# Reordering the seven expert block products and moving the bookkeeping of the deferred half-row sums in a GRU plus expert-choice FFN kernel

A Trainium2 kernel in Tile, reviewed for correctness before it was run.

## The reference

~~~python
import numpy as np
import jax
import jax.numpy as jnp
def _softmax(x, axis=-1):
    return jax.nn.softmax(x, axis=axis)
def _gelu(x):
    return jax.nn.gelu(x, approximate=True)
def _silu(x):
    return jax.nn.silu(x)
def _sigmoid(x):
    return jax.nn.sigmoid(x)
def _layernorm(x, axis=-1, eps=1e-05):
    m = jnp.mean(x, axis=axis, keepdims=True)
    v = jnp.var(x, axis=axis, keepdims=True)
    return (x - m) / jnp.sqrt(v + eps)
def _scatter_add(tgt, idx, src, axis=0):
    return tgt.at[idx].add(src)
def _segment_sum(src, seg, n):
    return jax.ops.segment_sum(src, seg, n)
kernel_name = 'mk_adaln_ffn_d1_seqx_r4_50c2d7'
def setup_inputs(seed: int=0):
    np.random.seed(seed)
    _w = jnp.asarray
    def _rec_inputs():
        import jax
        import jax.numpy as jnp
        _rk = jax.random.key(seed)
        x = -1.394e-06 + 0.9999 * jax.random.normal(jax.random.fold_in(_rk, 1), (16, 256, 512), jnp.float32)
        _lenS = 256 - jax.random.randint(jax.random.fold_in(_rk, 7), (16,), 0, max(1, 256 // 4) + 1, jnp.int32)
        _lenS2 = 256 - jax.random.randint(jax.random.fold_in(_rk, 8), (16,), 0, max(1, 256 // 4) + 1, jnp.int32)
        cond_2048 = -0.00499425 + 1.0058 * jax.random.normal(jax.random.fold_in(_rk, 11), (16, 512), jnp.float32)
        return (x, cond_2048)
    x, cond_2048 = _rec_inputs()
    def _L0_cond_setup():
        import jax, jax.numpy as jnp
        import numpy as np
        B, T, D = (16, 128, 512)
        key = jax.random.key(seed)
        k0, k1, k2, k3 = jax.random.split(key, 4)
        scale = 1.0 / np.sqrt(D)
        return {'initial_state': jax.random.normal(k0, (B, D), jnp.float32), 'inputs': jax.random.normal(k1, (B, T, D), jnp.float32), 'W_ih': jax.random.normal(k2, (D, 3 * D), jnp.float32) * scale, 'W_hh': jax.random.normal(k3, (D, 3 * D), jnp.float32) * scale, 'b_ih': jnp.zeros((3 * D,), jnp.float32), 'b_hh': jnp.zeros((3 * D,), jnp.float32)}
    _L0_cond_all = _L0_cond_setup()
    _L0_cond_in = {k: v for k, v in _L0_cond_all.items() if k in ('W_ih', 'W_hh', 'b_ih', 'b_hh')}
    del _L0_cond_all
    def _L0_ffn_setup():
        import jax, jax.numpy as jnp
        import numpy as np
        NUM_EXPERTS = 16
        C = 1.0
        key = jax.random.key(seed)
        k1, k2, k3 = jax.random.split(key, 3)
        b, s, h = (4, 512, 512)
        return {'x': jax.random.normal(k1, (b, s, h), dtype=jnp.float32), 'router_w': jax.random.normal(k2, (h, NUM_EXPERTS), dtype=jnp.float32) * 0.02, 'router_b': jnp.zeros((NUM_EXPERTS,), dtype=jnp.float32), 'expert_w': jax.random.normal(k3, (h, h), dtype=jnp.float32) * 0.02, 'expert_b': jnp.zeros((h,), dtype=jnp.float32)}
    _L0_ffn_all = _L0_ffn_setup()
    _L0_ffn_in = {k: v for k, v in _L0_ffn_all.items() if k in ('router_w', 'router_b', 'expert_w', 'expert_b')}
    del _L0_ffn_all
    return {'x': x, 'cond_2048': cond_2048, 'L0_cond_W_ih': _L0_cond_in['W_ih'], 'L0_cond_W_hh': _L0_cond_in['W_hh'], 'L0_cond_b_ih': _L0_cond_in['b_ih'], 'L0_cond_b_hh': _L0_cond_in['b_hh'], 'L0_ffn_router_w': _L0_ffn_in['router_w'], 'L0_ffn_router_b': _L0_ffn_in['router_b'], 'L0_ffn_expert_w': _L0_ffn_in['expert_w'], 'L0_ffn_expert_b': _L0_ffn_in['expert_b']}
def reference(x, cond_2048, L0_cond_W_ih, L0_cond_W_hh, L0_cond_b_ih, L0_cond_b_hh, L0_ffn_router_w, L0_ffn_router_b, L0_ffn_expert_w, L0_ffn_expert_b):
    import jax
    import jax.numpy as jnp
    def _L0_cond_ref(initial_state, inputs, W_ih, W_hh, b_ih, b_hh):
        import jax, jax.numpy as jnp
        import numpy as np
        B, T, D = (16, 128, 512)
        def cell(h, x):
            gi = x @ W_ih + b_ih
            gh = h @ W_hh + b_hh
            i_r, i_z, i_n = jnp.split(gi, 3, axis=-1)
            h_r, h_z, h_n = jnp.split(gh, 3, axis=-1)
            r = jax.nn.sigmoid(i_r + h_r)
            z = jax.nn.sigmoid(i_z + h_z)
            n = jnp.tanh(i_n + r * h_n)
            h_new = (1.0 - z) * n + z * h
            return (h_new, h_new)
        xs = jnp.swapaxes(inputs, 0, 1)
        _, hs = jax.lax.scan(cell, initial_state, xs)
        return jnp.swapaxes(hs, 0, 1)
    def _L0_ffn_ref(x, router_w, router_b, expert_w, expert_b):
        import jax, jax.numpy as jnp
        import numpy as np
        NUM_EXPERTS = 16
        C = 1.0
        b, s, h = x.shape
        bs = b * s
        k = min(int(bs * C / NUM_EXPERTS), bs)
        xf = x.reshape(bs, h)
        logits = xf @ router_w + router_b
        S = jax.nn.softmax(logits, axis=-1)
        G, idx = jax.lax.top_k(S.T, k)
        tokens = xf[idx]
        out = jnp.einsum('ekh,hd->ekd', tokens, expert_w) + expert_b
        weighted = G[..., None] * out
        y = jnp.zeros((bs, h), dtype=x.dtype).at[idx.reshape(-1)].add(weighted.reshape(-1, h))
        return y.reshape(b, s, h)
    x = x + _L0_ffn_ref(_L0_cond_ref(cond_2048, x, L0_cond_W_ih, L0_cond_W_hh, L0_cond_b_ih, L0_cond_b_hh), L0_ffn_router_w, L0_ffn_router_b, L0_ffn_expert_w, L0_ffn_expert_b)
    return x
_drawn_inputs = setup_inputs
def setup_inputs(seed=0):
    import zlib
    import numpy as np
    out = dict(_drawn_inputs(seed))
    spreads = {'L0_cond_b_ih': (0.0, 0.8),
     'L0_cond_b_hh': (0.0, 0.8),
     'L0_ffn_router_b': (0.0, 0.8),
     'L0_ffn_expert_b': (0.0, 0.718)}
    factors = {'cond_2048': 8.0, 'L0_cond_W_hh': 4.561, 'L0_ffn_router_w': 3.627}
    for name, (base, spread) in spreads.items():
        noise = np.random.default_rng([zlib.crc32(name.encode()), seed]).standard_normal(out[name].shape)
        drawn = base * np.exp(spread * noise) if base else spread * noise
        out[name] = jnp.asarray(drawn.astype(out[name].dtype))
    for name, factor in factors.items():
        out[name] = (out[name] * factor).astype(out[name].dtype)
    return out
~~~

## The kernel before

This version gave wrong values:

~~~text
output 0 (16, 256, 512): relative error 2.142e-01 (under 2e-2 is asked for); farthest at (0, 182, 253): -3.8912465572357178 for 1.6807135343551636
~~~

Parts that the change does not touch are left out, as marked.

~~~python
from contextlib import ExitStack
import concourse.bass as bass
import concourse.tile as tile
from concourse import mybir
from concourse.masks import make_identity
from concourse._compat import with_exitstack
F32 = mybir.dt.float32
BF16 = mybir.dt.bfloat16
F16 = mybir.dt.float16
I32 = mybir.dt.int32
AF = mybir.ActivationFunctionType
ALU = mybir.AluOpType
AX = mybir.AxisListType
@with_exitstack
def kernel_body(
    ctx: ExitStack,
    tc: tile.TileContext,
    x: bass.AP,
    cond: bass.AP,
    w_ih: bass.AP,
    w_hh: bass.AP,
    b_ih: bass.AP,
    b_hh: bass.AP,
    router_w: bass.AP,
    router_b: bass.AP,
    expert_w: bass.AP,
    expert_b: bass.AP,
    out: bass.AP,
):
    nc = tc.nc
    B, T, D = x.shape
    E = router_w.shape[1]
    P = 128
    QD = 32
    KC = D // P
    TG = P // B
    NG = T // TG
    TOPK = min(B * T // E, B * T)
    const = ctx.enter_context(tc.tile_pool(name="const", bufs=1))
    xs = const.tile([P, NG, D], F32, name="xs")
    ht = const.tile([P, NG, KC, P], F32, name="ht")
    HD = D // 2
    ewr = const.tile([P, KC, E + D], F32, name="ewr")
    wih = const.tile([P, KC, 3, D], F32, name="wih")
    lg = const.tile([P, E, NG], F32, name="lg")
    eb = const.tile([P, D], F32, name="eb")
    tot = const.tile([P, NG], F32, name="tot")
    QG = NG * E // P
    GH = P // E
    NQ = T // 4
    N_EARLY = 10
    HEAD_FILL, PLACE = 1, 122
    ident = const.tile([P, P], F32, name="ident")
    same_f = const.tile([P, P], F32, name="same_f")
    same_h = const.tile([P, P], F16, name="same_h")
    row_of = const.tile([P, GH], F32, name="row_of")
    ones_b = const.tile([P, B], F32, name="ones_b")
    zero = xs[:, NG - 1, D - P // 2 :].bitcast(BF16)
    nc.gpsimd.memset(zero, 0.0)
    make_identity(nc, ident)
    def make_masks():
        nc.gpsimd.memset(ones_b, 1.0)
        shift = GH.bit_length() - 1
        at = xs[:, 10, 0:3].bitcast(I32)
        nc.gpsimd.iota(at[:, 0:1], pattern=[[0, 1]], base=0, channel_multiplier=1)
        nc.vector.tensor_single_scalar(at[:, 1:2], at[:, 0:1], shift, ALU.logical_shift_right)
        nc.vector.tensor_single_scalar(at[:, 2:3], at[:, 0:1], GH - 1, ALU.bitwise_and)
        at_f = xs[:, 11, 0:3]
        nc.vector.tensor_copy(at_f, at)
        to_i = xs[:, 11, P : 3 * P].bitcast(I32).rearrange("p (o e h) -> p o e h", o=2, h=GH)
        nc.gpsimd.iota(to_i[:, 0, :, :], pattern=[[1, E], [0, GH]], base=0, channel_multiplier=0)
        nc.gpsimd.iota(to_i[:, 1, :, :], pattern=[[0, E], [1, GH]], base=0, channel_multiplier=0)
        to = xs[:, 10, P : 3 * P].rearrange("p (o n) -> p o n", o=2)
        nc.vector.tensor_copy(to, to_i.rearrange("p o e h -> p o (e h)"))
        nc.vector.tensor_scalar(same_f, to[:, 0, :], at_f[:, 1:2], None, ALU.is_equal)
        nc.vector.tensor_copy(same_h, same_f)
        nc.vector.tensor_scalar(row_of, to[:, 1, 0:GH], at_f[:, 2:3], None, ALU.is_equal)
    def begin_sums(bank):
        n = bank.shape[-1]
        nc.tensor.matmul(
            bank, zero, zero[:, 0:E].unsqueeze(1).to_broadcast([P, n // E, E]), start=True, stop=True
        )
    early_groups = list(range(N_EARLY))
    late_groups = [g for g in range(NG) if g not in early_groups]
    AHEAD = 6
    RING = NG - 5
    LATE_X = N_EARLY + 6
    def wide(g):
        return ht[:, g, :, :].rearrange("p k d -> p (k d)")
    ps_m = ctx.enter_context(tc.tile_pool(name="ps_m", bufs=2, space=bass.MemoryType.PSUM))
    ps_x = ctx.enter_context(tc.tile_pool(name="ps_x", bufs=1, space=bass.MemoryType.PSUM))
    def late_part(g, pe, k, cols):
        for j in range(KC):
            q = slice(QD * j, QD * (j + 1))
            nc.tensor.matmul(
                pe[q, cols],
                ht[:, g, k, q],
                ewr[:, k, E:][:, cols],
                start=False,
                stop=(k == KC - 1),
                tile_position=(0, QD * j),
                skip_group_check=True,
            )
    whole, halves_d = slice(0, D), [slice(0, HD), slice(HD, D)]
    lo, hi = halves_d
    pairs = [(g, g + 1) for g in range(N_EARLY, NG - 4, 2)]
    pool_of = [(ps_x, "x0"), (ps_x, "x1"), (ps_m, "pe"), (ps_m, "pe")]
    gated = []
    def new_bank(i, which):
        pool, tag = pool_of[2 * (i % 2) + which]
        return pool.tile([P, D], F32, name=tag, tag=tag)
    room = wih.rearrange("p k g d -> p (k g d)")
    blocks_of = lambda at, n: room[:, at : at + 2 * n].rearrange("p (k n) -> p k n", k=2)
    mixed = [blocks_of(2 * HD * i, HD) for i in range(4)]
    N_SETS = 3
    def set_of(ap):
        return [ap[:, HD * m : HD * (m + 1)].rearrange("p (k n) -> p k n", k=2) for m in range(4)]
    homes = [10, 12, 14, 2, 4]
    made = [set_of(xs[:, g : g + 2, :].rearrange("p g d -> p (g d)")) for g in homes]
    made += [set_of(room[:, 8 * HD + 4 * HD * i :]) for i in range(N_SETS)]
    parted = [room[:, 8 * HD + 4 * HD * N_SETS + HD * i :][:, 0:HD] for i in range(2)]
    parted.append(room[:, 11 * HD + 4 * HD * N_SETS :][:, 0:HD])
    eb_d = room[:, 10 * HD + 4 * HD * N_SETS :][:, 0:HD]
    def expert_block(h, cols):
        return ewr[:, 2 * h : 2 * h + 2, E:][:, :, cols]
    def mix(i):
        b11, b12, b21, b22 = (expert_block(h, cols) for h in range(2) for cols in (lo, hi))
        one, other = ((b12, b11), (b22, mixed[0]), (b22, b12), (b21, mixed[1]))[i]
        nc.vector.tensor_tensor(mixed[i], one, other, ALU.subtract)
    def state_block(g, h):
        return ht[:, g, 2 * h : 2 * h + 2, :]
    def make(i, m):
        g, g_ = pairs[i]
        a11, a12, a21, a22 = (state_block(at, h) for at in (g, g_) for h in range(2))
        s1, s2, s3, s4 = made[i]
        dst, one, other, op = (
            (s1, a21, a22, ALU.add),
            (s2, s1, a11, ALU.subtract),
            (s3, a11, a21, ALU.subtract),
            (s4, a12, s2, ALU.subtract),
        )[m]
        nc.vector.tensor_tensor(dst, one, other, op)
    banks_of = {}
    def bank_of(i, which):
        if (i, which) not in banks_of:
            banks_of[i, which] = new_bank(i, which)
        return banks_of[i, which]
    def region(i, name):
        which, half = {"a": (0, lo), "d": (0, lo), "e": (0, hi), "b": (1, lo), "c": (1, hi)}[name]
        return bank_of(i, which)[:, half]
    def preset_a(i):
        nc.scalar.copy(region(i, "a"), eb[:, lo])
    def preset_e(i):
        nc.scalar.copy(region(i, "e"), eb_d)
    def copy_of(i, dst, src):
        to = region(i, dst)
        nc.scalar.copy(to, region(i, src))
    ready = [g for g in early_groups if g not in range(2, 6)] + [2, 3, 4, 5]
    unsummed = []
    def drain(i, names):
        g, g_ = pairs[i]
        part = parted[i]
        for name in names:
            if name == "e":
                nc.scalar.copy(part, region(i, "e"))
                continue
            at, cols = {"a": (g, lo), "c": (g, hi), "d": (g_, lo), "b": (g_, hi)}[name]
            nc.scalar.copy(wide(at)[:, cols], region(i, name))
            if cols == hi:
                unsummed.append((at, part))
    def add_part():
        at, part = unsummed.pop(0)
        nc.vector.tensor_tensor(wide(at)[:, hi], wide(at)[:, hi], part, ALU.add)
        ready.append(at)
    in_turn = (0, 1, 3, 2)
    while_x = [(i, m) for i in range(len(homes)) for m in in_turn]
    ahead = [(i, m) for i in range(len(homes), len(pairs)) for m in in_turn]
    def load_tokens(g):
        nc.sync.dma_start(out=xs[:, g, :], in_=x[:, g * TG : (g + 1) * TG, :])
    def extra():
        if ahead and not (unsummed and len(ahead) % 2):
            make(*ahead.pop(0))
        elif unsummed:
            add_part()
    last_sums = {}
    last_items = [(g, whole) for g in range(NG - 4, NG - 1)] + [(NG - 1, lo), (NG - 1, hi)]
    def end_of(i):
        drain(i, "db")
        if i + 2 < len(pairs):
            unset.append(i + 2)
            if i == 0:
                preset_pair()
        else:
            rest = last_items[2:4] if i + 2 == len(pairs) else last_items[4:]
            later.extend((lambda n=n: new_bank(i, n), item) for n, item in enumerate(rest))
    later = []
    unset = []
    def preset_pair():
        i = unset.pop(0)
        preset_a(i)
        preset_e(i)
    def preset_last():
        bank, (g, cols) = later.pop(0)
        pe = bank()
        nc.scalar.copy(pe[:, cols], eb[:, cols])
        last_sums[g, cols.start] = pe
    def after(n, i):
        if n == 1:
            copy_of(i, "b", "a")
        elif n == 2:
            drain(i, "a")
        elif n == 3:
            drain(i, "c")
        elif n == 4:
            end_of(i)
        elif n == 5:
            drain(i, "e")
        elif n == 6:
            copy_of(i, "c", "b")
            if unset:
                preset_pair()
        else:
            copy_of(i, "d", "b")
            if i < len(homes):
                for g in range(homes[i], homes[i] + 2):
                    load_tokens(g)
    todo = []
    by_hand = [True]
    def catch_up():
        while todo:
            n, i = todo[0]
            del todo[0]
            after(n, i)
    def expert_product(n, i):
        g, g_ = pairs[i]
        s1, s2, s3, s4 = made[i]
        name, lhs, rhs = {
            1: ("a", state_block(g, 0), expert_block(0, lo)),
            2: ("a", state_block(g, 1), expert_block(1, lo)),
            3: ("c", s4, expert_block(1, hi)),
            4: ("d", state_block(g_, 1), mixed[3]),
            5: ("e", s1, mixed[0]),
            6: ("b", s2, mixed[1]),
            7: ("b", s3, mixed[2]),
        }[n]
        dst = region(i, name)
        for k in range(2):
            at = 0
            while at < HD:
                n_cols = HD - at if left[0] > 1 else min(P, HD - at)
                part = slice(at, at + n_cols)
                for j in range(KC):
                    q = slice(QD * j, QD * (j + 1))
                    nc.tensor.matmul(
                        dst[q, part],
                        lhs[:, k, q],
                        rhs[:, k, part],
                        start=False,
                        stop=(k == 1),
                        tile_position=(0, QD * j),
                        skip_group_check=True,
                    )
                at += n_cols
                left[0] -= n_cols // P
                if k == 1 and at == HD:
                    todo.append((n, i))
                    if not by_hand:
                        catch_up()
                yield
    def last_product(item, ks=range(KC)):
        g, cols = last_items[item]
        pe = last_sums[g, cols.start]
        for k in ks:
            late_part(g, pe, k, cols)
            if k == KC - 1:
                apply, send = gated
                apply(g, cols, pe[:, cols])
                send(g, cols)
            yield
    def late_parts():
        begin = (1, 0), (1, 1), (6, 0), (5, 0), (6, 1), (5, 1), (3, 0), (2, 0), (7, 0), (3, 1), (4, 0), (2, 1), (7, 1)
        for n, i in begin:
            yield from expert_product(n, i)
        for i in range(2, len(pairs)):
            for n, of in ((1, i), (4, i - 1), (6, i), (5, i), (3, i), (2, i), (7, i)):
                yield from expert_product(n, of)
        while later:
            preset_last()
        yield from last_product(0, range(0, 2))
        yield from expert_product(4, i)
        yield from last_product(0, range(2, KC))
        for item in range(1, len(last_items)):
            while later:
                preset_last()
            yield from last_product(item)
    parts = late_parts()
    left = [0]
    def expert_for(halves):
        left[0] += halves
        while left[0] > 0:
            next(parts)
    with (
        tc.tile_pool(name="wts", bufs=1) as wts,
        tc.tile_pool(name="xa", bufs=1) as xap,
        tc.tile_pool(name="xT", bufs=2) as xtp,
        tc.tile_pool(name="gates", bufs=1) as gp,
        tc.tile_pool(name="states", bufs=1) as sp,
        tc.tile_pool(name="ps_g", bufs=1, space=bass.MemoryType.PSUM) as ps_g,
    ):
        hs = sp.tile([P, KC, 2 * TG + 1, B], F32, name="hs")
        def slot(s):
            return 1 + (s - 1) % (2 * TG) if s else 0
        whh = wts.tile([P, KC, 3, D], F32, name="whh")
        bias = wts.tile([P, 4, P], F32, name="bias")
        ring = xs[:, RING:, :].rearrange("p g d -> p (g d)")[:, 0 : AHEAD * 3 * P].rearrange(
            "p (s g d) -> p s g d", g=3, d=P
        )
        W2 = 3 * D // 2
        C2 = 3 * P // 2
        spare = xs[:, RING:, :].rearrange("p g d -> p (g d)")[:, AHEAD * 3 * P : AHEAD * 3 * P + C2]
        t_flat = xs[:, RING - 9 : RING, :].rearrange("p g d -> p (g d)").rearrange(
            "p (t k n) -> p t k n", t=3, n=W2
        )
        t1, t2, nt4 = (t_flat[:, i] for i in range(3))
        sums = xs[:, RING - 10, :].rearrange("p (i m n) -> p i m n", i=4, m=2)
        rb = wts.tile([P, E], F32, name="rb")
        b_raw = xs[0:2, 3:6, :]
        b_n = xs[0:1, 6, :]
        c0 = xs[0:B, 7, :]
        ones = wts.tile([2, QD], F32, name="ones")
        nc.vector.memset(ones, 1.0)
        r_bank, n_bank, z_bank, l_bank = (ps_g.tile([P, D], F32, name=f"gates{i}") for i in range(4))
        x_bank0, x_bank1 = (ps_x.tile([P, D], F32, name=f"x{i}", tag=f"x{i}") for i in range(2))
        banks = [r_bank, n_bank, z_bank, x_bank0, x_bank1, l_bank]
        rr, hn, zz = ([bank[:, P * i : P * (i + 1)] for i in range(2)] for bank in (r_bank, n_bank, z_bank))
        lgt = l_bank[:, 0:P]
        def quadrant(j, m=QD):
            return slice(QD * j, QD * j + m)
        def columns(ap, j):
            return ap.rearrange("p (c j i) -> p j c i", j=KC, i=QD)[:, j]
        xT = {}
        def load_xa(g, xa, j, qs):
            for o in range(2):
                q = QD * j + B * o
                qs[o].dma_start(
                    out=xa[q : q + B],
                    in_=x[:, g * TG + o : (g + 1) * TG : 2, j * P : (j + 1) * P],
                )
        def load_x(g, j, s):
            cols = slice(j * P, (j + 1) * P)
            nc.gpsimd.tensor_copy(xs[0:1, g, cols][:, 0:1], hs[0:1, 0, slot(s), 0:1])
            nc.sync.dma_start(out=xs[:, g, cols], in_=x[:, g * TG : (g + 1) * TG, cols])
        def new_xa():
            return xap.tile([P, TG // 2, P], F32, name="xa")
        def turn_x(g, xa, pairs=slice(0, TG // 2)):
            if g not in xT:
                xT[g] = xtp.tile([P, TG // 2, P], F32, name="xt")
            nc.vector.transpose(
                xT[g][:, pairs, :].rearrange("p q (c r) -> p q c r", c=KC),
                xa[:, pairs, :].rearrange("p q (i c) -> p q c i", c=KC),
            )
        queues = (nc.sync, nc.scalar)
        ET = mybir.EngineType
        dummy = gp.tile([1, 1], F32, name="dummy")
        with tc.manual_schedule(engines={ET.SP, ET.Activation, ET.Pool}):
            def load_gate(gate, queue, ks=slice(0, KC)):
                queue.dma_start(
                    out=whh[:, ks, gate, :],
                    in_=w_hh[:, gate * D : (gate + 1) * D].rearrange("(c p) n -> p c n", c=KC)[:, ks, :],
                )
            def load_k(k, queue, cols):
                queue.dma_start(
                    out=wih[:, k].rearrange("p g d -> p (g d)")[:, cols],
                    in_=w_ih.rearrange("(p c) n -> p c n", c=KC)[:, k, cols],
                )
            half_k, third_k = 3 * D // 2, 2 * D
            nc.gpsimd.dma_start(out=c0, in_=cond)
            for queue, h in ((nc.scalar, 0), (nc.sync, 1)):
                queue.dma_start(
                    out=xs[P // 2 * h : P // 2 * (h + 1), 0, :], in_=x[B // 2 * h : B // 2 * (h + 1), 0:TG, :]
                )
            for k, at in enumerate((half_k, half_k, half_k, third_k)):
                load_k(k, nc.scalar, slice(0, at))
                if k == KC - 1:
                    nc.sync.dma_start(out=xs[:, 1, :], in_=x[:, TG : 2 * TG, :])
                load_k(k, nc.sync, slice(at, 3 * D))
            for gate in (0, 2, 1):
                for queue, ks in ((nc.scalar, slice(0, KC // 2)), (nc.sync, slice(KC // 2, KC))):
                    load_gate(gate, queue, ks)
            xa_next = new_xa()
            for c in range(KC):
                load_xa(2, xa_next, c, (nc.sync, nc.sync))
            nc.scalar.activation(dummy, ones[0:1, 0:1], AF.Sigmoid)
            for dst, src in (
                (b_raw[0:1], b_ih.rearrange("(o g d) -> o g d", o=1, d=D)),
                (b_raw[1:2], b_hh.rearrange("(o g d) -> o g d", o=1, d=D)),
                (b_n, b_hh[2 * D :].rearrange("(o d) -> o d", o=1)),
            ):
                nc.gpsimd.dma_start(out=dst, in_=src)
        def load_expert(part, s):
            first = (rb if part > KC else eb if part == KC else ewr[:, part])[0:1, 0:1]
            nc.gpsimd.tensor_copy(first, hs[0:1, 0, slot(s), 0:1])
            if part > KC:
                nc.sync.dma_start(out=rb, in_=router_b.rearrange("(o e) -> o e", o=1).to_broadcast([P, E]))
            elif part == KC:
                nc.sync.dma_start(out=eb, in_=expert_b.rearrange("(o d) -> o d", o=1).to_broadcast([P, D]))
            else:
                rows = slice(P * part, P * (part + 1))
                nc.sync.dma_start(out=ewr[:, part, 0:E], in_=router_w[rows, :])
                nc.sync.dma_start(out=ewr[:, part, E:], in_=expert_w[rows, :])
        def biases(bank):
            for i, rows in enumerate((b_raw[:, 0, :], b_raw[:, 1, :], b_raw[0:1, 2, :], b_n)):
                for j in range(KC):
                    nc.tensor.matmul(
                        bank[quadrant(j), P * i : P * (i + 1)],
                        ones[0 : rows.shape[0]],
                        columns(rows, j),
                        start=False,
                        stop=True,
                        tile_position=(0, QD * j),
                        skip_group_check=True,
                    )
        turned = gp.tile([P, P], F32, name="nT")
        def of_step(ap, odd):
            return ap.rearrange("p (c q b) -> p c q b", q=2, b=B)[:, :, odd, :]
        def gather(g, k):
            n = TG - 1 if g == NG - 1 else TG
            at = slot(g * TG + 1)
            nc.scalar.copy(
                ht[:, g, k, :].rearrange("p (b t) -> p b t", t=TG)[:, :, 0:n],
                hs[:, k, at : at + n, :].rearrange("p t b -> p b t"),
            )
        def logits(pl, ks, groups=range(KC), t=slice(0, TG)):
            by_t = lambda ap: ap.rearrange("p (b t) -> p b t", t=TG)[:, :, t]
            for k in ks:
                for g in groups:
                    q = quadrant(g % KC, E)
                    n = slice(0, P) if t == slice(0, TG) else None
                    nc.tensor.matmul(
                        pl[q, n] if n else by_t(pl[q]),
                        ewr[:, k, 0:E],
                        ht[:, g, k, n] if n else by_t(ht[:, g, k, :]),
                        start=False,
                        stop=(k == KC - 1),
                        tile_position=(0, QD * (g % KC)),
                        skip_group_check=True,
                    )
        def last_logits(pl):
            j = KC - 1
            for k in range(KC):
                nc.tensor.matmul(
                    pl[quadrant(j, E)].rearrange("p (b t) -> p b t", t=TG)[:, :, TG - 1],
                    ewr[:, k, 0:E],
                    hs[:, k, slot(T), :],
                    start=False,
                    stop=(k == KC - 1),
                    tile_position=(0, QD * j),
                    skip_group_check=True,
                )
                if k == KC // 2 - 1:
                    expert_for(1)
        def less_max(h, pl):
            l = gp.tile([P, KC, QD], F32, name="l")
            nc.vector.transpose(l.rearrange("p c e -> p (c e)"), pl)
            nc.vector.tensor_tensor(
                l[:, :, 0:E], l[:, :, 0:E], rb.unsqueeze(1).to_broadcast([P, KC, E]), ALU.add
            )
            mx = gp.tile([P, KC], F32, name="mx")
            nc.vector.tensor_reduce(mx, l[:, :, 0:E], AX.X, ALU.max)
            nc.vector.tensor_tensor(
                lg[:, :, KC * h : KC * (h + 1)],
                l[:, :, 0:E].rearrange("p c e -> p e c"),
                mx.unsqueeze(1).to_broadcast([P, E, KC]),
                ALU.subtract,
            )
        def softmax(gs, stage):
            w = lg[:, :, gs]
            if stage == 0:
                nc.scalar.activation(w, w, AF.Exp)
            elif stage == 1:
                nc.vector.tensor_reduce(tot[:, gs], w.rearrange("p e g -> p g e"), AX.X, ALU.add)
            elif stage == 2:
                nc.vector.reciprocal(tot[:, gs], tot[:, gs])
            else:
                n = gs.stop - gs.start
                nc.vector.tensor_tensor(w, w, tot[:, gs].unsqueeze(1).to_broadcast([P, E, n]), ALU.mult)
        pes = {}
        def expert_begin(g):
            pes[g] = ps_m.tile([P, D], F32, name="pe", tag="pe")
# ... lines 490 to 537 left out
        e_sum = l_bank[:, P : P + C2]
        def mixes(part, ks=slice(0, 2)):
            half = lambda h, cols: wih[:, 2 * h : 2 * h + 2].rearrange("p k g d -> p k (g d)")[:, :, cols]
            (b11, b12), (b21, b22) = ([half(h, cols) for cols in (low, high)] for h in range(2))
            dst, one, other = ((t1, b12, b11), (t2, b22, t1), (b12, b22, b12), (nt4, b21, t2))[part]
            nc.vector.tensor_tensor(dst[:, ks], one[:, ks], other[:, ks], ALU.subtract)
        def x_sums(g):
            of = xT[g].rearrange("p (m o) d -> p m o d", o=2)
            a11, a12, a21, a22 = (of[:, :, o, P // 2 * h : P // 2 * (h + 1)] for o in range(2) for h in range(2))
            s1, s2, s3, s4 = (sums[:, i] for i in range(4))
            nc.vector.tensor_tensor(s1, a21, a22, ALU.add)
# ... lines 549 to 554 left out
        def x_product(i, quad, parts=((0, C2),)):
            s_of = lambda n: sums[:, n - 1, quad % 2]
            at = lambda h, cols: [flat(2 * h + k)[:, cols] for k in range(2)]
            of = lambda t: [t[:, k] for k in range(2)]
            dst, lhs, rows = {
                1: lambda: (a_sum, x_of(quad, 0, 0), at(0, low)),
                2: lambda: (a_sum, x_of(quad, 0, 1), at(1, low)),
                3: lambda: (c_sum, s_of(4), at(1, high)),
                4: lambda: (d_sum, x_of(quad, 1, 1), of(nt4)),
                5: lambda: (e_sum, s_of(1), of(t1)),
                6: lambda: (b_sum, s_of(2), of(t2)),
                7: lambda: (b_sum, s_of(3), at(0, high)),
            }[i]()
# ... lines 568 to 601 left out
        idles = [ps_m.tile([P, D], F32, name="idle", tag="pe") for _ in range(2)]
# ... lines 603 to 605 left out
        with tc.manual_schedule(engines={ET.PE, ET.Activation, ET.DVE, ET.Pool}):
# ... lines 607 to 611 left out
            def spread_x(g, bank):
                xT[g] = xtp.tile([P, TG // 2, P], F32, name="xt")
# ... lines 614 to 660 left out
        with tc.manual_schedule(engines={ET.PE, ET.Activation, ET.DVE, ET.Pool, ET.SP}):
            seen = gp.tile([1, 8], F32, name="seen")
# ... lines 663 to 667 left out
            for s in range(T):
# ... lines 669 to 675 left out
                r = gp.tile([P, P], F32, name=f"r{odd}")
# ... lines 677 to 722 left out
                t, nT, zT = (
                    [gp.tile([P, P // 2], F32, name=f"{name}{half}") for half in range(2)]
                    for name in (f"t{odd}", "nT", "zT")
                )
                u, v = (
                    [gp.tile([P, KC // 2, B], F32, name=f"{name}{half}") for half in range(2)]
                    for name in ("u", "v")
                )
                zs = [gp.tile([P, P // 2], F32, name=f"zs{odd}{half}") for half in range(2)]
# ... lines 732 to 768 left out
                def turn_n(half):
                    nc.vector.transpose(nT[half], t[half])
                def turn_z(half, part=slice(0, P // 2)):
                    nc.vector.transpose(zT[half][:, part], zs[half][:, part])
                def less_n(half):
                    nc.vector.tensor_tensor(
# ... lines 775 to 827 left out
                if s == T - 12:
                    nc.vector.tensor_tensor(eb_d, eb[:, hi], eb[:, lo], ALU.subtract)
                if T - 12 <= s < T - 8:
                    mix(s - (T - 12))
# ... lines 832 to 865 left out
    with (
        tc.tile_pool(name="route", bufs=1) as rt,
        tc.tile_pool(name="work", bufs=2) as wk,
        tc.tile_pool(name="ps_s", bufs=1, space=bass.MemoryType.PSUM) as ps_s,
        tc.tile_pool(name="ps_n", bufs=1, space=bass.MemoryType.PSUM) as ps_n,
        tc.tile_pool(name="ps_e", bufs=2, space=bass.MemoryType.PSUM) as ps_e,
    ):
        sT = rt.tile([P, QG * P], F32, name="sT")
        ge = rt.tile([P, QG * P], BF16, name="ge")
        at_least = rt.tile([P, QG * P], F32, name="at_least")
        made.append(set_of(rt.tile([P, 4 * HD], F32, name="made")))
        parted += [rt.tile([P, HD], F32, name=f"part{i}") for i in range(len(pairs) - 3)]
        by_row = lambda ap: ap.rearrange("p (q b t) -> p b q t", q=QG, b=B)
        by_step = lambda ap: ap.rearrange("p b (q t) -> p b q t", q=QG)
        def count(at, name):
            cnt = wk.tile([P, 1], F16, name=name)
# ... lines 882 to 886 left out
        def by_bits(known, high, low, counts, meanwhile):
            below = (1 << low) - 1
            cand = wk.tile([P, 1], I32, name="cand")
            nc.vector.memset(cand, known | 1 << high)
            for bit in range(high, low - 1, -1):
# ... lines 892 to 897 left out
                off = wk.tile([P, 1], I32, name="off")
                nc.vector.tensor_scalar(off, n, float(TOPK), float(1 << bit), ALU.is_lt, ALU.mult)
                nxt = wk.tile([P, 1], I32, name="cand")
# ... lines 901 to 909 left out
        def above(counts):
            n = counts.shape[-1]
            too_few = rt.tile([P, n], F32, name="too_few")
            nc.vector.tensor_copy(too_few, counts)
            nc.vector.scalar_tensor_tensor(too_few, too_few, float(TOPK), too_few, ALU.is_lt, ALU.mult)
            room = rt.tile([P, 1], F32, name="room")
# ... lines 916 to 920 left out
        def gate_of(pg):
            gate = rt.tile([P, NG], F32, name="gate")
# ... lines 923 to 935 left out
        HIGH, LOW, KNOWN = 27, 13, 3 << 28
        NTOP, CHECK = 8, 36
        flag = rt.tile([1, 1], I32, name="flag")
        order = rt.tile([P, NTOP], F32, name="order")
        for i in range(NTOP):
            nc.gpsimd.memset(order[:, i : i + 1], float(i + 1))
        with tc.manual_schedule(engines={ET.PE, ET.Activation, ET.DVE}):
            bank = ps_s.tile([P, D], F32, name="bank", tag="s")
# ... lines 944 to 946 left out
            ps_last = ps_n.tile([P, P], F32, name="ps_last", tag="n")
# ... lines 948 to 962 left out
            most = rt.tile([P, NTOP], F32, name="most")
            nc.vector.max(out=most, in_=at_least)
            spread = rt.tile([P, GH, NTOP], F32, name="spread")
# ... lines 966 to 972 left out
            all_most = ps_n.tile([P, GH * NTOP], F32, name="all_most", tag="n")
# ... lines 974 to 977 left out
            kth = rt.tile([P, 1], F32, name="kth")
# ... lines 979 to 981 left out
            for q in range(QG):
                part = slice(q * P, (q + 1) * P)
                nc.vector.scalar_tensor_tensor(at_least[:, part], sT[:, part], kth, sT[:, part], ALU.is_ge, ALU.mult)
                sum_weights(q, pg)
                if q % 2:
# ... lines 987 to 989 left out
            later.extend((lambda: ps_e.tile([P, D], F32, name="pe", tag="pe"), item) for item in last_items[:2])
# ... lines 991 to 994 left out
            for n, _ in enumerate(parts):
# ... lines 996 to 1004 left out
                elif n == CHECK + 5:
                    n_at = ps_n.tile([P, 1], F32, name="n", tag="n")
                    nc.tensor.matmul(n_at, same_h, cnt, start=True, stop=True)
                    wrong = wk.tile([P, 1], F16, name="wrong")
                    nc.vector.tensor_scalar(wrong, n_at, float(TOPK), None, ALU.not_equal)
                elif n == CHECK + 10:
                    n_wrong = ps_n.tile([1, 1], F32, name="n_wrong", tag="n")
                    nc.tensor.matmul(n_wrong, wrong, wrong, start=True, stop=True)
                    nc.vector.tensor_copy(flag, n_wrong)
            assert not (ready or todo or ahead or unsummed) and n > CHECK + 10
        again = nc.values_load(flag, min_val=0, max_val=P)
        with tc.If(again > 0):
            before_f = rt.tile([P, P], F32, name="before_f")
            of_row = rt.tile([P, 1], F32, name="of_row")
            steps = rt.tile([P, GH], F32, name="steps")
# ... lines 1020 to 1027 left out
            keep = rt.tile([P, B, QG * TG], F32, name="keep")
# ... lines 1029 to 1034 left out
            eq = rt.tile([P, B, QG * TG], F32, name="eq")
            nc.vector.tensor_scalar(by_step(eq), by_row(sT), kth, None, ALU.is_equal)
            rank = rt.tile([P, B, QG * TG], F32, name="rank")
# ... lines 1038 to 1045 left out
            row = rt.tile([P, B], F32, name="row")
            nc.vector.tensor_scalar(row, rank[:, :, QG * TG - 1], -1.0, None, ALU.mult)
            upto = rt.tile([P, B], F32, name="upto")
            nc.vector.tensor_tensor_scan(upto, ones_b, row, 0.0, ALU.mult, ALU.add)
            nc.vector.tensor_tensor(upto, upto, row, ALU.subtract)
            n_first = ps_n.tile([P, B], F32, name="n_first", tag="n")
# ... lines 1052 to 1055 left out
            last = rt.tile([P, B], F32, name="last")
# ... lines 1057 to 1066 left out
            for g in range(NG):
                sums = wide(g)
                if g >= NG - 4:
                    sums = ps_e.tile([P, D], F32, name="pe", tag="pe")
# ... lines 1071 to 1074 left out
_INS = [
# ... lines 1076 to 1078 left out
_OUTS = [((16, 256, 512), "float32")]
def kernel(**inputs):
# ... lines 1081 to 1087 left out
    for name in _INS:
        a = _np.ascontiguousarray(inputs[name])
        arrays[f"in_{name}_dram"] = a
        args.append(nc.dram_tensor(f"in_{name}_dram", a.shape, _mybir.dt.from_np(a.dtype), kind="ExternalInput").ap())
    for i, (shape, dtype) in enumerate(_OUTS):
        dt = _mybir.dt.from_np(_np.dtype(dtype))
        args.append(nc.dram_tensor(f"out_{i}_dram", shape, dt, kind="ExternalOutput").ap())
# ... lines 1095 to 1100 left out
~~~

## The change

The expert matmul for nine pairs of token groups is done with seven block products per pair. Results are drained back over the states in `ht`, and the fifth product is kept apart in `parted` and added to the upper half columns later. The change issues product 2 before product 3, and product 5 after product 3, so that the state block product 2 reads is still intact when `drain(i, "c")` writes its result over it. Because the fifth product now finishes after the drain of `c`, the queueing of the deferred add moves to the drain of `e`.

~~~diff
--- before.py
+++ after.py
@@ -162,13 +162,12 @@
         part = parted[i]
         for name in names:
             if name == "e":
                 nc.scalar.copy(part, region(i, "e"))
+                unsummed.append((g, part))
                 continue
             at, cols = {"a": (g, lo), "c": (g, hi), "d": (g_, lo), "b": (g_, hi)}[name]
             nc.scalar.copy(wide(at)[:, cols], region(i, name))
-            if cols == hi:
-                unsummed.append((at, part))
     def add_part():
         at, part = unsummed.pop(0)
         nc.vector.tensor_tensor(wide(at)[:, hi], wide(at)[:, hi], part, ALU.add)
         ready.append(at)
@@ -277,13 +276,13 @@
                 apply(g, cols, pe[:, cols])
                 send(g, cols)
             yield
     def late_parts():
-        begin = (1, 0), (1, 1), (6, 0), (5, 0), (6, 1), (5, 1), (3, 0), (2, 0), (7, 0), (3, 1), (4, 0), (2, 1), (7, 1)
+        begin = (1, 0), (1, 1), (6, 0), (2, 0), (6, 1), (2, 1), (3, 0), (5, 0), (7, 0), (3, 1), (4, 0), (5, 1), (7, 1)
         for n, i in begin:
             yield from expert_product(n, i)
         for i in range(2, len(pairs)):
-            for n, of in ((1, i), (4, i - 1), (6, i), (5, i), (3, i), (2, i), (7, i)):
+            for n, of in ((1, i), (4, i - 1), (6, i), (2, i), (3, i), (5, i), (7, i)):
                 yield from expert_product(n, of)
         while later:
             preset_last()
         yield from last_product(0, range(0, 2))
~~~

## The check

The check is the build for the chip, then a run in the instruction-level simulator with its race detector on. The run must end, and the outputs must be finite and agree with the reference within bounds. The ways it can end:

A. it passes
B. a data race: two accesses to the same memory (SBUF, PSUM or DRAM) that nothing orders, a PSUM bank conflict among them
C. a semaphore race: a wait that different increments can meet, or an increment or clear that is not ordered with a wait and can change what the wait sees
D. deadlock or hang: instructions wait on each other for ever, whether the build finds the cycle, the simulator stops, or the run times out
E. NaN or inf turns up in an output or on the way
F. wrong values: finite, but they differ from the reference by more than the check allows
G. a read of memory that was never written or still holds another tile's data, or an access out of bounds
H. the build refuses the kernel: no space, an operand or instruction that the hardware rules do not allow, or a check of the builder such as low-precision accumulation
I. the chip stops the program with an error

## The review, before the run

**What the old order broke.** `wide(g)[:, hi]` and `state_block(g, 1)` are the same bytes of `ht`. Product 2 reads that block as its `lhs`, and `drain(i, "c")` writes it after product 3. The old order 6, 5, 3, 2 therefore computed product 2 from a drained result. That matches the reported element: t=182 is group 22, the first of a pair, and column 253 is in `lo`. The new order 6, 2, 3, 5, 7 closes this, in `begin` as well.

**Algebra.** With `mixed` and `made` as written:
- a = P1+P2.
- c = P1+P6+P3, plus P5 from `part`.
- d = P1+P6+P7+P4.
- b = P1+P6+P7, plus P5 from `part`.

`eb_d` is preset in `e`, so both upper halves, `(g, hi)` and `(g_, hi)`, need `part`. Product 5 goes only to region `e`.

**Least trusted: `drain` and `unsummed`.** The old lines `if cols == hi: unsummed.append((at, part))` fired twice per pair: for `c` with `at = g`, and for `b` with `at = g_`. The new line `unsummed.append((g, part))` fires once, for `g` only. `end_of` still calls `drain(i, "db")`, but draining `b` now queues nothing.

`add_part` is the only visible code that adds `part`, and its `ready.append(at)` is the only visible append to `ready`. Counting for NG=32:
- `pairs` is (10,11) to (26,27), nine pairs.
- `ready` starts with the 10 early groups.
- Formerly 18 groups were appended, giving 28. The four in `last_items` made 32.
- Now 9 are appended, giving 19, and 23 with the last four.

Groups 11, 13, …, 27 never enter `ready`. `last_items` does not contain them, since it starts at 28. They are thus never applied or sent on the normal path. The unchanged hidden lines cannot already be sending them, or the old version would have sent them twice.

The closing `assert not (ready or todo or ahead or unsummed)` only tests that the lists are empty. A group that was never queued passes it.

**What the output then holds.** Visible setup gives initial arrays only to inputs; `out_0_dram` is only declared. Nine groups of 8 steps, 72 of 256 steps per batch row, are never stored. The simulator leaves unwritten memory as NaN, so the finiteness test should fail before any tolerance matters. The `tc.If(again > 0)` block loops over all NG groups and could write them, but it is meant for a failed top-k count. If it ran, `(g_, hi)` would still lack P5 and the values would be wrong.

**Checked and found safe.**
- Region `a` against `d` (same half bank): `a` is drained after 2, and `copy_of(i, "d", "b")` comes after 7.
- `copy_of(i, "b", "a")` comes after 1 and before 2 adds to `a`; `todo` is FIFO.
- `c` is drained before `e` in every sequence, so the queued add for `g` sees both operands.
- Bank reuse: `e` of pair i is drained before `end_of(i)`, which precedes the preset of pair i+2.
- `parted` has 3+6=9 buffers and `made` has 5+3+1=9 sets, one per pair.
- Accumulation flags and tile positions are unchanged, and ordering between engines still follows tile dependencies.

**Smaller doubts.**
- `drain(i, "a")` now overwrites a11 two products earlier, so `make(i, 2)`, which reads a11 for s3, must be emitted by then. `extra` prefers `ahead`, and a pair takes at least 14 yields for 4 makes, so there is probably room.
- The hidden loop could pop `ready` unconditionally and raise while building. Its pacing suggests a guard.

Chances: A 2%, B 2%, C 1%, D 1%, E 75%, F 11%, G 4%, H 3%, I 1%.

Forecast: E.

## The result

The version produced NaN or inf.

~~~text
output 0 (16, 256, 512): relative error nan (under 2e-2 is asked for); farthest at (0, 88, 0): nan for 1.3492928743362427; 589824 of 2097152 elements are not finite
~~~

## The repair

A later version passed the same check. Against the failing version:

~~~diff
--- before.py
+++ after.py
@@ -179,18 +179,19 @@
     def extra():
         if ahead and not (unsummed and len(ahead) % 2):
             make(*ahead.pop(0))
         elif unsummed:
             add_part()
     last_sums = {}
     last_items = [(g, whole) for g in range(NG - 4, NG - 1)] + [(NG - 1, lo), (NG - 1, hi)]
     def end_of(i):
         drain(i, "db")
+        unsummed.append((pairs[i][1], parted[i]))
         if i + 2 < len(pairs):
             unset.append(i + 2)
             if i == 0:
                 preset_pair()
         else:
             rest = last_items[2:4] if i + 2 == len(pairs) else last_items[4:]
             later.extend((lambda n=n: new_bank(i, n), item) for n, item in enumerate(rest))
     later = []
     unset = []
~~~

## Why

**The fault.** Each pair of token groups `(g, g_)` needs its fifth product added to two upper halves. The product is parked in `parted[i]`, and `add_part` adds it to `wide(at)[:, hi]` and then runs `ready.append(at)`. That is the only visible append to `ready`, so an entry in `unsummed` carries two duties: the late add, and the release of the group.

Before the change, `drain` queued an entry whenever `cols == hi`. That happened twice per pair, for `c` with `at = g` and for `b` with `at = g_`. The change removed

`if cols == hi:`
`unsummed.append((at, part))`

and put `unsummed.append((g, part))` in the `e` branch. That line fires once per pair, for `g` only. `end_of` still calls `drain(i, "db")`, which copies `b` into `(g_, hi)` but queues nothing. The second group of each pair gets neither its late add nor its release.

**The arithmetic.** B = 16 gives TG = 8 and NG = 32. `pairs` runs from (10, 11) to (26, 27), nine pairs, so groups 11, 13, …, 27 are lost. One group is 16 × 8 × 512 = 65536 output elements, and nine are 589824, the count the tool prints. The element named, (0, 88, 0), has t = 88 = 8 × 11, so it lies in group 11, the second of the first pair.

Column 0 matters. Eighteen missing upper halves would give the same count, but column 0 is in `lo`. Whole groups are missing. The printed code gives `out_0_dram` no initial values, and the simulator fills unwritten memory with NaN, so rows never sent read as NaN.

Nothing stops this earlier. `assert not (ready or todo or ahead or unsummed)` tests that the lists are empty, and a group that was never queued leaves them empty.

**The repair.** Its one line, `unsummed.append((pairs[i][1], parted[i]))` in `end_of`, restores the second entry. It stands after `drain(i, "db")`, so `(g_, hi)` has been written. Product 5 precedes product 4 for every pair: (5, 0) comes before (4, 0) in `begin`, (5, 1) is in `begin` and (4, 1) in the first trip of the loop, each later (4, i - 1) comes one trip after (5, i - 1), and product 4 of the last pair follows the loop. `parted[i]` has therefore been drained too. The queue again gets 18 entries. The repair is a cure, since both the add and the release return, and the later version passed.

**What is unrelated.** The reorder that puts product 2 before product 3 did not cause the NaN; it is kept in the passing version. It stops product 2 from reading `state_block(g, 1)` after `drain(i, "c")` has overwritten it. That accounts for the earlier wrong values by reading, but no run isolates it. The entry in the `e` branch is also kept: with product 5 now after product 3, `part` is not yet written when `c` is drained.

**Not settled.** The loop that empties `ready` is left out, so that it alone sends these groups is inferred from the count and the element. That the `tc.If(again > 0)` block, which loops over all groups, did not fill the gap is likewise inferred.

## On a chip

Yes, it would do harm: by the printed code, nine of the 32 groups are never sent on the normal path, so 72 of 256 steps in each batch row would keep whatever the output buffer held before. The NaN itself comes from the simulator's fill; nothing shown says what those bytes hold on a chip, so the result could be finite and wrong with no error raised.

## The review in hindsight

The review was right, in cause and in letter. The deciding step was counting what the removed lines had done: "fired twice per pair: for `c` with `at = g`, and for `b` with `at = g_`", against one append now. It then followed `add_part` to `ready.append(at)` and saw that the lost entry cost a whole group, not just a term of the sum. That is the reason to expect NaN rather than finite wrong values, and its 72 of 256 steps equals the 589824 elements reported. It also saw why the closing assert stays silent.

One inference is weaker than it reads: "The unchanged hidden lines cannot already be sending them, or the old version would have sent them twice." The old version failed its check, so it was no proof that nothing was sent twice. The conclusion held, but it rested on `ready` being the only visible release for these groups.

## What to carry to other kernels

When a queueing line moves from a general condition to one named case, count how often it fired before and after, and for which arguments. If a queue entry also releases work to a later stage, losing one loses a whole output region, not just one term. An assert that work lists end empty cannot see work that was never queued; comparing the groups released, each counted once, with the full list would. A count of non-finite elements that divides exactly into whole tiles can point to stores that never happened; whole tiles computed from NaN could give the same count, so check it against the named element and the code.
